# A change to a kernel

A Trainium2 kernel in raw Bass. Each change is traced through the code before it is run; then its result is given, and at the end why.

## The inputs

The reference program's inputs, by name, type and shape:

~~~text
x: float32 [3125, 128]
src: int32 [53125]
dst: int32 [53125]
edge_attr_4: float32 [53125, 4]
edge_type_64: int32 [53125]
L0_gnn_W_w: float32 [128, 128]
L0_gnn_W_b: float32 [128]
L0_gnn_a_w: float32 [4, 64]
L0_gnn_a_b: float32 [4]
L1_gnn_W: float32 [128, 128]
L2_gnn_agg_W: float32 [128, 128]
L2_gnn_agg_b: float32 [128]
L2_gnn_edge_W1: float32 [4, 128]
L2_gnn_edge_b1: float32 [128]
L2_gnn_edge_W2: float32 [128, 1]
L2_gnn_edge_b2: float32 [1]
L2_gnn_upd_W1: float32 [256, 128]
L2_gnn_upd_b1: float32 [128]
L2_gnn_upd_W2: float32 [128, 128]
L2_gnn_upd_b2: float32 [128]
L2_gnn_ln_g: float32 [128]
L2_gnn_ln_b: float32 [128]
L2_gnn_res_W: float32 [128, 128]
L3_gnn_W_self: float32 [128, 128]
L3_gnn_b_self: float32 [128]
L3_gnn_W_msg: float32 [128, 128]
L3_gnn_b_msg: float32 [128]
L3_gnn_rel_emb: float32 [64, 128]
~~~

## The kernel

This version passes the check below. Parts that the changes do not touch are left out, as marked.

~~~python
import concourse.bass as bass
from concourse import mybir
from contextlib import ExitStack
fp32 = mybir.dt.float32
bf16 = mybir.dt.bfloat16
i32 = mybir.dt.int32
ALU = mybir.AluOpType
ACT = mybir.ActivationFunctionType
AX = mybir.AxisListType.X
PE_E = mybir.EngineType.PE
P = 128
F = 128
H = 4
FH = F // H
# ... lines 15 to 24 left out
KB = 3
# ... lines 26 to 32 left out
def gnn_kernel(nc, ins, out):
    N = ins["x"].shape[0]
    E = ins["src"].shape[0]
    NB = -(-N // P)
# ... lines 37 to 39 left out
    NG = NCH // U
    NIT = NG // R
    GE = U * P
    FULLP = E // GE
    REM = E - FULLP * GE
    NWIN = 2 * NB - 1
    BANKS = -(-NB // 4)
    ABANKS = (NWIN - 1) // 7 + 1
    NSLOT = NWIN + ABANKS - 1
# ... lines 49 to 57 stand in the diff
    tab += [nc.dram_tensor(f"tab{n}", (NN, F), fp32, kind="Internal").ap() for n in (1, 2, 3)]
    win_d = nc.dram_tensor("win_d", (1, NCH), fp32, kind="Internal").ap()
    rel_d = nc.dram_tensor("rel_d", (1, NCH * P), bf16, kind="Internal").ap()
    typ_d = nc.dram_tensor("typ_d", (1, NCH * P), bf16, kind="Internal").ap()
    ctx = ExitStack()
    with ctx:
        def sb(name, shape, dt=fp32):
            return ctx.enter_context(nc.sbuf_tensor(name, shape, dt))
        def sem(name):
            return ctx.enter_context(nc.semaphore(name))
        X = sb("X", [P, NB, F])
# ... lines 69 to 74 left out
        T1 = sb("T1", [P, NB, F])
        nx = sb("nx", [P, max(NB * F, GE * 4)])
        NX = nx[:, 0:NB * F].rearrange("p (b f) -> p b f", f=F)
        attr = nx[:, 0:GE * 4]
        T1f = T1[:, :, :].rearrange("p b f -> p (b f)")
# ... lines 80 to 121 left out
        Wu2 = sb("Wu2", [F, F])
# ... lines 123 to 133 left out
        aw = sb("aw", [P, H, 2, FH])
# ... lines 135 to 145 left out
        lng = sb("lng", [P, F])
# ... lines 147 to 186 left out
        rden = sb("rden", [P, NB, H])
# ... lines 188 to 190 left out
        mean = sb("mean", [P, NB])
        rstd = sb("rstd", [P, NB])
# ... lines 193 to 202 left out
        PS = ctx.enter_context(nc.psum_tensor("PS", [P, 4096], fp32))
        B7 = PS[:, 3584:4096]
# ... lines 205 to 244 left out
        xt_ready = sem("xt_ready")
        mm0 = sem("mm0")
        mm0_used = sem("mm0_used")
        mm2 = sem("mm2")
        mm2_used = sem("mm2_used")
        silu2 = sem("silu2")
        table_ready = [sem(f"table_ready{n}") for n in range(4)]
        norm_act = sem("norm_act")
# ... lines 253 to 258 stand in the diff
        xr_used = sem("xr_used")
        upx = sem("upx")
        upx_used = sem("upx_used")
        up1_sum = sem("up1_sum")
        var_ready = sem("var_ready")
        std_ready = sem("std_ready")
        wself_in = sem("wself_in")
        wself_ready = sem("wself_ready")
# ... lines 267 to 304 left out
        up1 = sem("up1")
        up1_act = sem("up1_act")
        up2 = sem("up2")
        post3 = sem("post3")
        out_done = sem("out_done")
        passed = sem("passed")
        g_ready = sem("g_ready")
        g_idx_ready = sem("g_idx_ready")
# ... lines 313 to 319 stand in the diff
        def row(v):
# ... lines 321 to 329 stand in the diff
            g = eng.value_load(npass_i[0:1, 1:2], min_val=0, max_val=1)
            return n, g
        @block.sync
        def _(sp):
            sp.wait_ge(padded, 1)
            if NB > 1:
                sp.dma_start(X[:, 0:NB - 1, :], ins["x"][0:(NB - 1) * P, :].rearrange("(b p) f -> p b f", p=P)).then_inc(x_in, 16)
            sp.dma_start(X[0:LASTR, NB - 1, :], ins["x"][(NB - 1) * P:N, :]).then_inc(x_in, 16)
            for dst, src in [(W0[:, 0:F], ins["W_w"]), (aw[:, :, :, :].rearrange("p h t f -> p (h t f)"), row(ins["a_w"].rearrange("h f -> (h f)"))),
                             (b0[:, 0:F], row(ins["W_b"])), (ab[:, :], row(ins["a_b"]))]:
                sp.dma_start(dst, src).then_inc(w0_in, 16)
            sp.wait_ge(padded, 3)
            for k, name in enumerate(("src", "dst", "typ")):
# ... lines 343 to 352 left out
            loads = [
# ... lines 354 to 358 left out
                (Wu2[:, :], ins["upd_W2"]), (bu2[:, :], row(ins["upd_b2"])), (lng[:, :], row(ins["ln_g"])),
# ... lines 360 to 364 left out
            assert len(loads) == W_LOADS
            for dst, src in loads:
                sp.dma_start(dst, src).then_inc(w_in, 16)
            sp.wait_ge(lists_ready, 3)
            sp.dma_start(win_d.rearrange("o (g u) -> (o g) u", u=U), cwin[0:NG, :]).then_inc(lists_out, 16)
            sp.dma_start(typ_d.rearrange("o (g j) -> (o g) j", j=GE), typ_b[0:NG, :]).then_inc(lists_out, 16)
            sp.wait_ge(lists_out, 32)
            sp.dma_start(winB[:, :], win_d.to_broadcast([P, NCH])).then_inc(lists_in, 16)
# ... lines 373 to 392 stand in the diff
                        sp.dma_start(idx[:, r * U:(r + 1) * U], srcT[:, r * U:(r + 1) * U]).then_inc(idx_in[r], 16)
                    npass, _ = passes_of(sp)
                with sp.Fori(0, npass) as ps:
                    k = L // 3
                    def row_load(turn, it, r):
                        sp.wait_ge(row_free[k], turn * R + (r + 1))
                        sp.dma_start(rowB[:, r, :], (rel_d, typ_d)[k][:, bass.ds(it * (R * GE) + r * GE, GE)].to_broadcast([P, GE])).then_inc(row_in[k][r], 16)
                    if L == 0:
# ... lines 401 to 403 left out
                        sp.sem_inc(passed, 1)
# ... lines 405 to 407 left out
                    def iteration(it, last):
                        turn = ps * NIT + it
                        for r in range(R):
                            sp.wait_ge(idx_used[L], turn * R + (r + 1))
                            sp.dma_start(idx[:, r * U:(r + 1) * U],
                                         srcT[:, bass.ds(it * (R * U) + (R + r) * U, U)]).then_inc(idx_in[r], 16)
                            if L in (0, 3):
                                if r < R - 2:
                                    row_load(turn, it, r + 2)
                                elif not last:
                                    row_load(turn + 1, it + 1, r + 2 - R)
# ... lines 419 to 430 stand in the diff
            nc.gpsimd.iota(m16_i[:, :], pattern=[[0, P // 16], [1, 16]], base=0, channel_multiplier=0).then_inc(iotas, 1)
            nc.gpsimd.iota(pcol_i[:, :], pattern=[[0, 1]], base=0, channel_multiplier=1).then_inc(iotas, 1)
            nc.gpsimd.memset(attr[:, :], 0.0).then_inc(pool_pads, 1)
            nc.gpsimd.memset(nd[:, :, :], 0.0).then_inc(pool_pads, 1)
            nc.gpsimd.memset(wr[:, :, :, :], 1.0).then_inc(pool_pads, 1)
            nc.gpsimd.memset(den[:, :, :], 0.0).then_inc(pool_pads, 1)
            nc.gpsimd.memset(ar[:, :], 1.0).then_inc(pool_pads, 1)
            nc.gpsimd.memset(zeros[:, :], 0.0).then_inc(pool_pads, 1)
            def gather(L, turn, loads):
                width = ROW0 if L == 0 else F
                for r in range(R):
                    pool.wait_ge(slot_free[L], turn * R + (r + 1))
                    pool.wait_ge(idx_in[r], loads * 16 + 16)
                    pool.sem_inc(passed, 1)
                    for u in range(U):
                        s = r * U + u
# ... lines 447 to 453 stand in the diff
                with pool.Fori(0, NB * NCH) as n:
                    pool.wait_ge(g_idx_ready, n + 1)
# ... lines 456 to 475 stand in the diff
                else:
                    with pool.Fori(0, npass * NIT) as turn:
                        gather(L, turn, pool.snap(npass * (L * NIT) + turn))
        @block.scalar
        def _(act):
            act.wait_ge(w0_tr, 1)
            nc.scalar.copy(W0T, B7[:, 0:F]).then_inc(w0_cp, 1)
            act.wait_ge(w0_tr, 2)
            nc.scalar.copy(W0[:, F:KW], B7[:, 0:2 * H]).then_inc(w0_cp, 1)
            for i in range(BANKS):
                act.wait_ge(xt_tr, i + 1)
                nc.scalar.copy(XT[:, cols(i)], PS[:, cols(i)]).then_inc(xt_ready, 1)
            def columns(i):
                return PS[:, i * 512:i * 512 + U * P].rearrange("p (u g) -> p u g", u=U)[:, :, 0:NG]
# ... lines 490 to 508 left out
                    act.wait_ge(t_ready, g + 1)
                    nc.scalar.activation(wr[:, r, :, 0:H], tt[:, r, :, :], ACT.Exp).then_inc(w_ready, 1)
                    act.wait_ge(part_dve, g * 2 + 1)
                    nc.scalar.copy(p[:, 16:32], left[:, :]).then_inc(part_act, 1)
                    act.wait_ge(part_act, g * 2 + 2)
                    nc.scalar.copy(p[:, 48:80], p[:, 0:32]).then_inc(dup_done, 1)
                    nc.scalar.copy(p[:, 80:96], p[:, 0:16]).then_inc(dup_done, 1)
            def normalise(n, dst):
                for h, (b0_, b1_) in enumerate(((0, HNB), (HNB, NB))):
# ... lines 518 to 525 stand in the diff
                o = nc.scalar.activation(T1[:, b, :], ident[:, :], ACT.Copy, scale=rc[:, b:b + 1])
            o.then_inc(rc_diag, 1)
            normalise(1, X)
            for i in range(BANKS):
                act.wait_ge(rc_bc, i + 1)
                nc.scalar.copy(rcB[:, cols(i)], PS[:, cols(i)]).then_inc(rc_cp, 1)
            act.wait_ge(part_dve, npass * (NIT * R * 2))
            act.wait_ge(dup_done, npass * (NIT * R * 2))
            act.sem_inc(passed, 1)
# ... lines 535 to 539 left out
                    act.wait_ge(attr_tr, g + 1)
                    nc.scalar.copy(arT[0:ATK, :], B7[0:ATK, 0:HALF].bitcast(bf16)).then_inc(attr_T, 1)
                    act.wait_ge(hid_mm, g + 1)
                    act.wait_ge(hid_free, g + 1)
                    nc.scalar.activation(hid[:, :, :].rearrange("p u f -> p (u f)"), B7, ACT.Silu).then_inc(hid_act, 1)
            act.wait_ge(hid_free, npass * (NIT * R) + 1)
            nc.scalar.activation(ew[:, :], ew[:, :], ACT.Sigmoid, bias=be2[:, 0:1]).then_inc(ew_ready, 1)
            normalise(2, X)
            for i in range(BANKS):
# ... lines 549 to 555 stand in the diff
            for i in range(BANKS):
                act.wait_ge(up1_sum, i + 1)
                nc.scalar.activation(T1f[:, cols(i)], T1f[:, cols(i)], ACT.Silu).then_inc(up1_act, 1)
            normalise(3, T1)
            normalise(4, X)
            normalise(5, X)
        @block.vector
        def _(dve):
            done = [0]
# ... lines 565 to 569 left out
            def loose(instr):
                done[0] += 1
                instr.then_inc(dve_order, 1)
                return done[0]
            def settle():
                dve.wait_ge(dve_order, done[0])
            for L in range(2):
                dve.sem_inc(row_free[L], R)
            dve.sem_inc(bank7_free, 1)
            dve.sem_inc(vals_ready[1], 1)
            dve.sem_inc(hid_free, 1)
            V.memset(X[:, NB - 1, :], 0.0).then_inc(padded, 1)
# ... lines 582 to 600 left out
            loose(V.scalar_tensor_tensor(pmod[:, :], ptmp[:, :], -float(NREL), pcol[:, :], ALU.mult, ALU.add))
            settle()
            dve.sem_inc(consts, 1)
            dve.wait_ge(w0_in, 16 * W0_LOADS)
            for half in range(2):
                v = aw[:, :, 1 - half, :]
                loose(V.tensor_tensor(hv[:, half, :].rearrange("p (h f) -> p h f", h=H), ident[:, :].rearrange("p (h f) -> p h f", h=H), v, ALU.mult))
                loose(V.tensor_tensor(hv[:, 2 + half, :].rearrange("p (h f) -> p h f", h=H), b0[:, 0:F].rearrange("p (h f) -> p h f", h=H), v, ALU.mult))
            settle()
# ... lines 610 to 623 left out
            tmp = T1f[0:NG, 0:GE]
            link(V.scalar_tensor_tensor(tmp, edge_f[0:NG, 1, :], 0.5 * PAD_DST, edge_f[0:NG, 1, :], ALU.is_lt, ALU.mult))
            link(V.tensor_reduce(cmax[0:NG, :], tmp.rearrange("p (u j) -> p u j", u=U), AX, ALU.max))
            link(V.scalar_tensor_tensor(cspan[0:NG, :], cwin[0:NG, :], -float(HALF), cmax[0:NG, :], ALU.mult, ALU.add))
            link(V.tensor_scalar(cspan[0:NG, :], cspan[0:NG, :], float(P), None, ALU.is_ge))
            link(V.tensor_reduce(viol[0:NG, :], cspan[0:NG, :], AX, ALU.max))
            def copy_xt(L):
                for i in range(BANKS):
                    dve.wait_ge(xt_tr, BANKS * L + i + 1)
                    V.tensor_copy(XT[:, cols(i)], PS[:, cols(i)]).then_inc(xt_ready, 1)
            for i in range(KGROUPS):
                if i == KGROUPS - 2:
# ... lines 636 to 640 left out
                b = range(KB * i, min(KB * (i + 1), NB))
                q = PS[:, i % 7 * 512:i % 7 * 512 + KW * len(b)].rearrange("p (b k) -> p b k", k=KW)
                s = slice(b[0], b[-1] + 1)
                loose(V.tensor_tensor(T0[:, s, :], q[:, :, 0:ROW0], b0[:, 0:ROW0].unsqueeze(1).to_broadcast([P, len(b), ROW0]), ALU.add))
                V.tensor_tensor(sd[:, s, :], q[:, :, ROW0:KW], b0[:, ROW0:KW].unsqueeze(1).to_broadcast([P, len(b), H]), ALU.add).then_inc(mm0_used, 1)
            dve.wait_ge(mm0_used, KGROUPS)
# ... lines 647 to 649 left out
            link(V.tensor_scalar(ext[:, H:2 * H], ext[:, H:2 * H], -1.0, None, ALU.mult))
            dve.sem_inc(ext_ready, 1)
            dve.wait_ge(ext_tr, 1)
            link(V.tensor_reduce(exc[:, :], B7[0:2 * H, 0:P], AX, ALU.max))
            V.tensor_scalar(exq[:, :], ident[0:2 * H, 0:2 * H], exc[:, 0:1], None, ALU.mult).then_inc(ext_diag, 1)
# ... lines 655 to 661 left out
            link(V.tensor_tensor(isfast[:, :], bad[:, :], rng1[:, :], ALU.mult))
            link(V.tensor_scalar(gen[:, :], isfast[:, :], -1.0, 1.0, ALU.mult, ALU.add))
            loose(V.tensor_scalar(npass_f[:, 0:1], gen[:, :], float(NB - 1), 1.0, ALU.mult, ALU.add))
            loose(V.tensor_copy(npass_f[:, 1:2], gen[:, :]))
            loose(V.tensor_scalar(pstep[:, :], gen[:, :], 2.0, None, ALU.mult))
            link(V.tensor_copy(mx[:, :, :], exB[:, 0:H].unsqueeze(1).to_broadcast([P, NB, H])))
            V.tensor_copy(npass_i[:, :], npass_f[:, :]).then_inc(npass_ready, 1)
            def places(ps):
                V.tensor_scalar(cwinc[0:NG, :], cwin[0:NG, :], isfast[0:NG, 0:1], pb[0:NG, 0:1], ALU.mult, ALU.add).then_inc(place_step, 1)
                dve.wait_ge(place_step, ps * 2 + 1)
                r3 = T1f[0:NG, 0:GE].rearrange("p (u j) -> p u j", u=U)
                V.scalar_tensor_tensor(r3, cwinc[0:NG, :].unsqueeze(2).to_broadcast([NG, U, P]), -float(HALF),
                                       edge_f[0:NG, 1, :].rearrange("p (u j) -> p u j", u=U), ALU.mult, ALU.add).then_inc(place_step, 1)
                dve.wait_ge(place_step, ps * 2 + 2)
                V.tensor_scalar(relc[0:NG, :], T1f[0:NG, 0:GE], -1.0, float(P), ALU.max, ALU.min).then_inc(relc_ready, 1)
# ... lines 677 to 679 left out
            with dve.If(general == 1):
# ... lines 681 to 684 left out
                with dve.Fori(0, NB) as w:
                    with dve.Fori(0, NCH) as c:
# ... lines 687 to 690 left out
                        V.tensor_scalar(g_ohm[:, :], g_oh[:, :], BIG, -BIG, ALU.mult, ALU.add).then_inc(g_ready, 1)
                        dve.wait_ge(g_got, n * 16 + 16)
                        for h in range(H):
                            V.tensor_scalar(g_dg[:, h, :], ident[:, :], g_row[:, F + h:F + h + 1], None, ALU.mult).then_inc(g_ready, 1)
# ... lines 695 to 701 left out
            def leaky(dst, src):
                link(V.scalar_tensor_tensor(dst, src, SLOPE, src, ALU.mult, ALU.max))
# ... lines 704 to 706 left out
            dve.sem_inc(node_ready, 1)
            link(V.tensor_tensor(zz[:, :, :], sd[:, :, :], ss, ALU.add))
            leaky(wself[:, :, :], zz[:, :, :])
            V.tensor_tensor(wself[:, :, :], wself[:, :, :], nodeE[:, :, H:2 * H], ALU.subtract).then_inc(wself_in, 1)
# ... lines 711 to 726 left out
            settle()
            link(V.tensor_copy(nd3[:, :, 0, :], nd[:, :, :]))
            link(V.tensor_tensor(ndr[:, :, :], nd[:, :, :], nd3[:, :, 0, :], ALU.subtract))
            link(V.tensor_copy(nd3[:, :, 1, :], ndr[:, :, :]))
            link(V.tensor_tensor(nd3[:, :, 2, :], ndr[:, :, :], nd3[:, :, 1, :], ALU.subtract))
            dve.sem_inc(nd_ready, 1)
            dve.wait_ge(lists_in, 16)
            def set_pass(L, ps):
                base = ps * PASS_STEPS
                chain = pass_set[L]
                V.tensor_scalar(winc[:, :], winB[:, :], isfast[:, 0:1], pb[:, 0:1], ALU.mult, ALU.add).then_inc(chain, 1)
                dve.wait_ge(chain, base + 1)
                V.scalar_tensor_tensor(relT[:, :], winc[:, :], -float(HALF), dstT[:, :], ALU.mult, ALU.add).then_inc(chain, 1)
# ... lines 740 to 742 left out
                V.tensor_scalar(slot_i[:, :], win_i[:, :], 37.0, None, ALU.mult).then_inc(chain, 1)
# ... lines 744 to 748 left out
                dve.sem_inc(passed, 1)
            def one_hot(L, it, r, weighted=False):
                for u in range(U):
                    c = it * (R * U) + (r * U + u)
                    o = V.tensor_scalar(oh[:, r * U + u, :], iota[:, :], relT[:, bass.ds(c, 1)],
                                        ew[:, bass.ds(c, 1)] if weighted else None,
                                        ALU.is_equal, *([ALU.mult] if weighted else []))
                o.then_inc(oh_ready[L], 1)
            with dve.Fori(0, npass) as ps:
                dve.wait_ge(slot_free[0], ps * (NIT * R) + R)
                set_pass(0, ps)
                def masks(it, r):
# ... lines 761 to 766 left out
                    dve.sem_inc(row_free[0], 1)
                def iteration(it, last):
                    turn = ps * NIT + it
                    for r in range(R):
                        g = turn * R + r
                        dve.wait_ge(got[0][r], turn * (16 * U) + 16 * U)
                        dve.sem_inc(idx_used[0], 1)
# ... lines 774 to 780 left out
                        V.scalar_tensor_tensor(lz[:, r, :, :], z[:, r, :, :], SLOPE, z[:, r, :, :], ALU.mult, ALU.max).then_inc(lz_done, 1)
                        dve.wait_ge(lz_done, g + 1)
                        V.tensor_tensor(lz[:, r, :, :], lz[:, r, :, :], dn[:, r, :, H:2 * H], ALU.subtract).then_inc(t_sub, 1)
# ... lines 784 to 788 left out
                        V.tensor_tensor(left[:, :], e, p[:, 0:16], ALU.subtract).then_inc(part_dve, 1)
                        if r + 1 < R:
                            masks(it, r + 1)
                        elif not last:
# ... lines 793 to 795 left out
                        V.tensor_tensor(v, v, wr[:, r, :, 0:H].unsqueeze(3).to_broadcast([P, U, H, FH]), ALU.mult).then_inc(vals_ready[0], 1)
                        dve.wait_ge(part_act, g * 2 + 2)
                        dve.wait_ge(part_dve, g * 2 + 1)
                        V.tensor_tensor(p[:, 32:48], left[:, :], p[:, 16:32], ALU.subtract).then_inc(part_dve, 1)
# ... lines 800 to 807 left out
            def read_sums(L, op, other):
                if ABANKS > 1:
                    hi = PS[:, 0:512 * ABANKS].rearrange("p (k n) -> p k n", n=512)
                    link(V.tensor_copy(shared[:, 1:ABANKS, :], hi[:, 1:ABANKS, 0:SHARED]))
                    link(V.tensor_tensor(hi[:, 0:ABANKS - 1, STRIDE:512], hi[:, 0:ABANKS - 1, STRIDE:512], shared[:, 1:ABANKS, :], ALU.add))
                for k in range(ABANKS):
                    n0 = STRIDE * k + (SHARED if k else 0)
                    n1 = min(STRIDE * k + 512, NN)
                    c = PS[:, n0 + SHARED * k:n1 + SHARED * k]
# ... lines 817 to 829 left out
            settle()
            for k in range(ABANKS):
                a0 = 7 * k + 1 - k % 2
                n = len(range(a0, min(7 * k + 7, NWIN), 2))
                if n:
                    b0_ = a0 // 2
                    f = sdn[:, a0 + k:a0 + k + 2 * n - 1:2, :]
                    lo, hi = den[0:HALF, b0_ + 1:b0_ + 1 + n, :], den[HALF:P, b0_:b0_ + n, :]
                    loose(V.tensor_tensor(lo, lo, f[0:HALF], ALU.add))
                    loose(V.tensor_tensor(hi, hi, f[HALF:P], ALU.add))
            settle()
            link(V.tensor_tensor(rden[:, :, :], den[:, :, 0:H], wself[:, :, :], ALU.add))
            link(V.reciprocal(rden[:, :, :], rden[:, :, :]))
            link(V.tensor_scalar(rc[:, :], den[:, :, H], 1.0, None, ALU.max))
            loose(V.tensor_scalar(cnt[:, :], den[:, :, H], 1.0, None, ALU.min))
            link(V.reciprocal(rc[:, :], rc[:, :]))
            dve.sem_inc(cnt_ready, 1)
            def psum4(i):
                return PS[:, cols(i)].rearrange("p (b f) -> p b f", f=F)
            norms = [0]
            def pipeline(banks, steps):
                marks = {}
                for t in range(banks[0], banks[-1] + len(steps)):
# ... lines 853 to 863 stand in the diff
                return m
            def normalise(dst, *steps):
                norms[0] += 1
# ... lines 867 to 873 stand in the diff
                    loose(V.tensor_tensor(mb[:, s], st[:, s, 2], st[:, s, 5], ALU.add))
                    settle()
                    loose(V.tensor_scalar(mean[:, s], mean[:, s], 0.5, None, ALU.mult))
# ... lines 877 to 899 stand in the diff
            for k, n in enumerate((48, 80, 96)):
                loose(V.tensor_scalar(psel[:, k:k + 1], pcol[:, :], float(n), None, ALU.is_lt))
            settle()
            link(V.tensor_tensor(psel[:, 2:3], psel[:, 2:3], psel[:, 1:2], ALU.subtract))
            link(V.tensor_tensor(psel[:, 1:2], psel[:, 1:2], psel[:, 0:1], ALU.subtract))
            for k in range(3):
                loose(V.scalar_tensor_tensor(psel[:, k:k + 1], pcol[:, :], float(ATT + k), psel[:, k:k + 1], ALU.is_equal, ALU.add))
            def two_parts(src, p1, p2):
                link(V.tensor_copy(p1, src))
                link(V.tensor_tensor(src, src, p1, ALU.subtract))
                link(V.tensor_copy(p2, src))
                link(V.tensor_tensor(src, src, p2, ALU.subtract))
# ... lines 912 to 914 left out
            link(V.tensor_scalar(We1b[:, :], ohT[:, 0, :], psel[:, 0:1], None, ALU.mult))
            link(V.scalar_tensor_tensor(We1b[:, :], ohT[:, 1, :], psel[:, 1:2], We1b[:, :], ALU.mult, ALU.add))
            link(V.scalar_tensor_tensor(We1b[:, :], We1, psel[:, 2:3], We1b[:, :], ALU.mult, ALU.add))
# ... lines 918 to 922 left out
            dve.sem_inc(parts_ready, 1)
# ... lines 924 to 935 left out
            with dve.Fori(0, npass) as ps:
# ... lines 937 to 941 left out
                def iteration1(it, last):
                    for r in range(R):
# ... lines 944 to 946 left out
                        elif not last:
                            masks1(it + 1, 0)
                        dve.wait_ge(hid_act, g + 1)
                        V.tensor_tensor(hid[:, :, :], hid[:, :, :], We2[:, :].unsqueeze(1).to_broadcast([P, U, F]), ALU.mult).then_inc(prod_done, 1)
                        dve.wait_ge(prod_done, g + 1)
                        V.tensor_reduce(ew[:, bass.ds(it * (R * U) + r * U, U)], hid[:, :, :], AX, ALU.add).then_inc(hid_free, 1)
                masks1(0, 0)
                with dve.Fori(0, NIT - 1) as it:
                    iteration1(it, False)
                iteration1(NIT - 1, True)
            dve.wait_ge(slot_free[1], npass * (NIT * R) + R)
            read_sums(1, ALU.add, XT)
# ... lines 959 to 965 stand in the diff
                s = slice(b[0], b[-1] + 1)
                dve.wait_ge(mm2, i + 1)
                V.tensor_tensor(NX[:, s, :], psum4(i), bagg[:, :].unsqueeze(1).to_broadcast([P, len(b), F]), ALU.add).then_inc(mm2_used, 1)
            for i in range(BANKS):
                dve.wait_ge(silu2, i + 1)
                dve.wait_ge(xr, i + 1)
                V.tensor_tensor(NX[:, nodes(i), :], psum4(i), bu2[:, :].unsqueeze(1).to_broadcast([P, len(blocks(i)), F]), ALU.add).then_inc(xr_used, 1)
            dve.wait_ge(xr_used, BANKS)
            loose(V.tensor_tensor(X[:, :, :], X[:, :, :], lnb[:, :].unsqueeze(1).to_broadcast([P, NB, F]), ALU.add))
            dve.wait_ge(ew_ready, 1)
            reset_pass()
# ... lines 977 to 996 stand in the diff
            def self_part(i):
                dve.wait_ge(xr, BANKS + i + 1)
                V.tensor_tensor(NX[:, nodes(i), :], psum4(i), bias3[:, nodes(i), :], ALU.add).then_inc(xr_used, 1)
            for i in range(BANKS):
                self_part(i)
            dve.wait_ge(xr_used, 2 * BANKS)
            loose(V.tensor_tensor(NX[:, :, :], NX[:, :, :], X[:, :, :], ALU.add))
            reset_pass()
            with dve.Fori(0, npass) as ps:
                dve.wait_ge(slot_free[3], ps * (NIT * R) + R)
                set_pass(3, ps)
                def masks3(it, r):
# ... lines 1009 to 1014 left out
                    dve.sem_inc(row_free[1], 1)
                def iteration3(it, last):
                    turn = ps * NIT + it
                    for r in range(R):
                        if r + 1 < R:
                            masks3(it, r + 1)
                        elif not last:
                            masks3(it + 1, 0)
                        dve.wait_ge(got[3][r], turn * (16 * U) + 16 * U)
                        dve.sem_inc(idx_used[3], 1)
                        dve.wait_ge(rel_ready, turn * R + (r + 1))
                        v = vals[:, r * U:(r + 1) * U, 0:F]
                        V.tensor_tensor(v, v, B7.rearrange("p (u f) -> p u f", u=U), ALU.add).then_inc(vals_ready[1], 1)
                masks3(0, 0)
                with dve.Fori(0, NIT - 1) as it:
                    iteration3(it, False)
                iteration3(NIT - 1, True)
            dve.wait_ge(slot_free[3], npass * (NIT * R) + R)
            read_sums(3, ALU.mult, rcB)
# ... lines 1034 to 1040 stand in the diff
            for L in range(4):
                pe.sem_inc(slot_free[L], R)
            pe.wait_ge(consts, 1)
# ... lines 1044 to 1053 stand in the diff
            def dense(dst_sem, ready, terms):
                for i in range(BANKS):
                    for s, before, ahead, most in ready:
                        pe.wait_ge(s, before + min(i + 1 + ahead, most))
                    for b in blocks(i):
                        for k, (lhs, rhs) in enumerate(terms):
                            o = T.matmul(PS[:, b * P:(b + 1) * P], lhs[:, b * P:(b + 1) * P], rhs,
                                         start=k == 0, stop=k == len(terms) - 1)
                    o.then_inc(dst_sem, 1)
            def zero_banks(n=7):
                for i in range(n):
                    T.matmul(PS[:, i * 512:(i + 1) * 512], zeros[0:1, 0:P], zeros[0:1, :], start=True, stop=False, skip_group_check=True)
            pe.wait_ge(w0_in, 16 * W0_LOADS)
            T.transpose(B7[:, 0:F], W0[:, 0:F], ident[:, :]).then_inc(w0_tr, 1)
            pe.wait_ge(w0_cp, 1)
            pe.wait_ge(heads_ready, 1)
            T.matmul(B7[:, 0:2 * H], W0T, A[:, :], start=True, stop=True).then_inc(w0_tr, 1)
            pe.wait_ge(x_in, 16 * (1 + (NB > 1)))
            x_transposed(0)
            def list_columns(k, bank):
                for u in range(U):
                    o = T.transpose(PS[:, bank * 512 + u * P:bank * 512 + u * P + NG], edge_f[0:NG, k, u * P:(u + 1) * P], ident[0:NG, 0:NG])
# ... lines 1076 to 1079 left out
            for i in range(KGROUPS):
                b = range(KB * i, min(KB * (i + 1), NB))
                pe.wait_ge(xt_ready, max(b[-1] // 4, min(i, BANKS - 1)) + 1)
                if i >= 7:
                    pe.wait_ge(mm0_used, i - 6)
                for k, n in enumerate(b):
                    o = T.matmul(PS[:, i % 7 * 512 + k * KW:i % 7 * 512 + (k + 1) * KW], XT[:, n * P:(n + 1) * P], W0[:, :], start=True, stop=True)
# ... lines 1087 to 1091 left out
            T.transpose(B7[0:2 * H, 0:P], ext[:, :], ident[:, :]).then_inc(ext_tr, 1)
            pe.wait_ge(ext_diag, 1)
            T.matmul(B7[:, 0:2 * H], ones[0:2 * H, :], exq[:, :], start=True, stop=True)
            T.matmul(B7[:, 2 * H:2 * H + 1], ones[:, :], viol[:, :], start=True, stop=True).then_inc(ext_bc, 1)
            pe.wait_ge(mm0_used, KGROUPS)
            pe.wait_ge(attr_in, 16 * (1 + (REM > 0)))
            av = attr[:, :].rearrange("p (u j k) -> p u k j", u=U, k=4)
            for k in range(4):
                for u in range(U):
                    o = T.transpose(PS[:, k * 512 + u * P:k * 512 + u * P + NG], av[0:NG, u, k, :], ident[0:NG, 0:NG])
# ... lines 1102 to 1104 left out
            T.transpose(B7[:, 0:P], Wmr[:, :], ident[:, :])
            T.transpose(B7[:, P:2 * P], Wsr[:, :], ident[:, :]).then_inc(wt_tr, 1)
            pe.wait_ge(wt_used, 1)
            npass, general = passes_of(pe)
            with pe.If(general == 1):
                with pe.Fori(0, NB) as w, pe.Fori(0, NCH) as c:
                    n = pe.snap(w * NCH + c)
                    pe.wait_ge(g_ready, n * 8 + w + 8)
                    T.matmul(B7, g_oh[:, :], g_dg[:, :, :].rearrange("p h e -> p (h e)"), start=True, stop=False)
                    T.matmul(B7, g_ohm[:, :], ident4[:, :, :].rearrange("p h e -> p (h e)"), start=False, stop=True).then_inc(g_mm, 1)
            pe.wait_ge(node_ready, 1)
            T.matmul(B7[:, 0:NB * 2 * H], swap[:, :], nodeE[:, :, :].rearrange("p b k -> p (b k)"), start=True, stop=True).then_inc(node_sw, 1)
# ... lines 1117 to 1127 left out
            def scatter(r, u, w):
                s = r * U + u
                return T.matmul(PS[:, bass.ds(w * HALF, P)], vals[:, s, 0:F], oh[:, s, :],
                                start=False, stop=False, skip_group_check=True)
            with pe.Fori(0, npass) as ps:
                pe.wait_ge(pass_set[0], ps * PASS_STEPS + PASS_STEPS)
                pe.sem_inc(passed, 1)
                def fetch(it, r, wins):
# ... lines 1136 to 1138 left out
                    for u in range(U):
                        o = T.matmul(B7[:, NDP0 + u * NDP:NDP0 + (u + 1) * NDP], ohT[:, r % R, u * P:(u + 1) * P],
                                     ndf[:, bass.ds(wins[u] * NDP, NDP)], start=False, stop=False, skip_group_check=True)
                    o.then_inc(sd_ready, 1)
                def iteration(it, last):
                    wins = slots(it, 0 if last else 1)
                    for r in range(R):
# ... lines 1146 to 1154 left out
                        for u in range(U):
                            o = T.matmul(DENP[:, bass.ds(wins[r][u] * DW, DW)], oh[:, r * U + u, :], wr[:, r, u, :],
# ... lines 1157 to 1164 left out
            T.matmul(B7[:, 0:NSLOT * DW], swap[:, :], D[:, :, :].rearrange("p w k -> p (w k)"), start=True, stop=True).then_inc(den_sw, 1)
            for i in range(BANKS):
                pe.wait_ge(acc_read, min(i + 2, ABANKS))
                for b in blocks(i):
                    o = T.transpose(PS[:, b * P:(b + 1) * P], AG[:, b * P:(b + 1) * P], ident[:, :])
# ... lines 1170 to 1172 left out
            for u in range(U):
                T.matmul(B7[:, u * F:(u + 1) * F], S[:, u, :], eW1[:, :], start=True, stop=False)
                o = T.matmul(B7[:, u * F:(u + 1) * F], S1[:, :], eb1[:, :], start=False, stop=True)
            o.then_inc(we1_mm, 1)
            pe.wait_ge(rc_diag, 1)
            pe.wait_ge(xt_ready, BANKS * 2)
            for i in range(BANKS):
                for b in blocks(i):
                    o = T.matmul(PS[:, b * P:(b + 1) * P], ones[:, :], T1[:, b, :], start=True, stop=True)
                o.then_inc(rc_bc, 1)
            pe.wait_ge(rc_cp, BANKS)
            zero_banks()
            pe.wait_ge(parts_ready, 1)
            with pe.Fori(0, npass) as ps:
                pe.wait_ge(pass_set[1], ps * PASS_STEPS + PASS_STEPS)
                pe.sem_inc(passed, 1)
                with pe.Fori(0, NIT) as it:
                    turn = pe.snap(ps * NIT + it)
                    wins = slots(it)
                    for r in range(R):
                        g = turn * R + r
                        pe.wait_ge(attr_cp, g + 1)
                        T.transpose(B7[:, 0:HALF].bitcast(bf16), ar[:, :], identb[:, :]).then_inc(attr_tr, 1)
                        pe.wait_ge(oh_ready[1], g + 1)
                        pe.wait_ge(got[1][r], turn * (16 * U) + 16 * U)
                        pe.sem_inc(idx_used[1], 1)
                        scatter(r, 0, wins[r][0])
                        pe.wait_ge(attr_T, g + 1)
                        T.matmul(B7, arT[0:ATK, :], We1b[0:ATK, :], start=True, stop=True).then_inc(hid_mm, 1)
# ... lines 1202 to 1204 left out
            dense(post1, [(acc_read, ABANKS, 1, ABANKS)], [(AG, W1[:, :])])
            x_transposed(2)
            dense(mm2, [(xt_ready, BANKS * 2, 0, BANKS)], [(XT, Wagg[:, :])])
            dense(xr, [(mm2_used, 0, 0, BANKS)], [(XT, Wres[:, :])])
            for i in range(BANKS):
                pe.wait_ge(xr_used, i + 1)
                T.matmul(PS[:, cols(i)], Wu1[:, 0, :], XT[:, cols(i)], start=True, stop=True).then_inc(upx, 1)
            pe.wait_ge(upx_used, BANKS)
            zero_banks()
            with pe.Fori(0, npass) as ps:
                pe.wait_ge(pass_set[2], ps * PASS_STEPS + PASS_STEPS)
                pe.sem_inc(passed, 1)
                with pe.Fori(0, NIT) as it:
                    turn = pe.snap(ps * NIT + it)
                    wins = slots(it)
                    for r in range(R):
                        pe.wait_ge(oh_ready[2], turn * R + (r + 1))
                        pe.wait_ge(got[2][r], turn * (16 * U) + 16 * U)
                        pe.sem_inc(idx_used[2], 1)
# ... lines 1224 to 1233 stand in the diff
            zero_banks()
            pe.wait_ge(ew_ready, 1)
            pe.sem_inc(passed, 1)
            with pe.Fori(0, npass) as ps:
                pe.wait_ge(pass_set[3], ps * PASS_STEPS + PASS_STEPS)
                pe.sem_inc(passed, 1)
                def relations(turn, r):
                    pe.wait_ge(ohT_ready[1], turn * R + (r + 1))
                    pe.wait_ge(vals_ready[1], turn * R + (r + 1))
                    for u in range(U):
                        for k in range(2):
                            o = T.matmul(B7[:, u * F:(u + 1) * F], ohT[:, r % R, u * P:(u + 1) * P], relb[:, k, :], start=k == 0, stop=k == 1)
# ... lines 1246 to 1262 left out
            dense(post3, [(acc_read, ABANKS * 3, 1, ABANKS)], [(AG, WmT[:, :])])
_INS = {'x': 'x', 'src': 'src', 'dst': 'dst', 'attr': 'edge_attr_4', 'typ': 'edge_type_64',
# ... lines 1265 to 1285 left out
~~~

## The check

Each version is built for the chip and then run in the instruction-level simulator with its race detector on. The run must end, and the outputs must be finite and agree with the reference within bounds. A version can fail by a data race, a semaphore race, a deadlock, NaN or inf, wrong values, a read of memory that it has not written, or a refusal by the build. The simulator fills memory that was never written with NaN and refuses most reads of bytes that still belong to an earlier tile.

## Change 1, to the kernel above

~~~diff
--- before.py
+++ after.py
@@ -49,9 +49,15 @@
     assert BANKS <= 7 and ABANKS <= 7 and NG <= P and NWIN * 37 < 7 * 256 + 37 and NB > 1
     HBANK = (BANKS + 1) // 2
     HNB = min(4 * HBANK, NB)
+    QBANK = HBANK // 2
+    QNB = 4 * QBANK
     KGROUPS = -(-NB // KB)
     def blocks(i):
         return range(4 * i, min(4 * i + 4, NB))
+    def nodes(i):
+        return slice(blocks(i)[0], blocks(i)[-1] + 1)
+    def piece_of(i):
+        return 0 if i < QBANK else 1 if i < HBANK else 2
     def cols(i):
         return slice(blocks(i)[0] * P, (blocks(i)[-1] + 1) * P)
     tab = [nc.dram_tensor("tab0", (NN, ROW0), fp32, kind="Internal").ap()]
@@ -253,6 +259,9 @@
         norm_dve = sem("norm_dve")
         scale_ready = sem("scale_ready")
         wk_ready = sem("wk_ready")
+        div_done = sem("div_done")
+        x_added = sem("x_added")
+        g_done = sem("g_done")
         cnt_ready = sem("cnt_ready")
         bias3_step = sem("bias3_step")
         xr = sem("xr")
@@ -313,7 +322,9 @@
         g_got = sem("g_got")
         g_mm = sem("g_mm")
         block = ctx.enter_context(nc.Block())
-        ACT_REST = (NB - HNB) // 2
+        ACT1 = range(0, HNB - 3)
+        ACT2 = range(NB - (NB - HNB) // 2, NB)
+        assert QNB <= ACT1[-1]
         PASS_STEPS = 7
         W_LOADS = 21
         W0_LOADS = 4
@@ -321,9 +332,11 @@
             return v.rearrange("(o f) -> o f", o=1).to_broadcast([P, v.shape[0]])
         def col(v):
             return v.rearrange("(f o) -> f o", o=1)
-        def norm_wait(eng, n):
-            eng.wait_ge(norm_act, 2 * n)
-            eng.wait_ge(norm_dve, n)
+        def norm_wait(eng, n, piece=2):
+            eng.wait_ge(norm_act, 3 * n - 2 + piece)
+            if piece:
+                eng.wait_ge(norm_dve, 2 * n - 2 + piece)
+        PIECES = [(0, QNB), (QNB, HNB), (HNB, NB)]
         def passes_of(eng):
             eng.wait_ge(npass_ready, 1)
             n = eng.value_load(npass_i[0:1, 0:1], min_val=1, max_val=NB)
@@ -373,20 +386,14 @@
             for L in range(4):
                 rows = {0: T0[:, :, :], 1: X[:, :, :], 2: T1[:, :, :], 3: X[:, :, :]}[L]
                 t = tab[L].rearrange("(b p) f -> p b f", p=P)
-                if L == 0:
-                    sp.wait_ge(mm0_used, -(-HNB // KB))
-                elif L == 2:
-                    sp.wait_ge(silu2, HBANK)
-                else:
-                    sp.wait_ge(norm_act, 2 * (L if L == 1 else 4) - 1)
-                sp.dma_start(t[:, 0:HNB, :], rows[:, 0:HNB, :]).then_inc(table_ready[L], 16)
-                if L == 2:
-                    sp.wait_ge(silu2, BANKS)
-                elif L:
-                    norm_wait(sp, L if L == 1 else 4)
-                else:
-                    sp.wait_ge(mm0_used, KGROUPS)
-                sp.dma_start(t[:, HNB:NB, :], rows[:, HNB:NB, :]).then_inc(table_ready[L], 16)
+                for piece, (b0_, b1_) in enumerate(PIECES):
+                    if L == 0:
+                        sp.wait_ge(mm0_used, -(-b1_ // KB))
+                    elif L == 2:
+                        sp.wait_ge(silu2, -(-b1_ // 4))
+                    else:
+                        norm_wait(sp, L if L == 1 else 4, piece)
+                    sp.dma_start(t[:, b0_:b1_, :], rows[:, b0_:b1_, :]).then_inc(table_ready[L], 16)
                 if L == 0:
                     sp.wait_ge(edge_tr_used, 1)
                     for r in range(R):
@@ -419,12 +426,12 @@
                     with sp.Fori(0, NIT - 1) as it:
                         iteration(it, False)
                     iteration(NIT - 1, True)
-            sp.wait_ge(norm_act, 2 * 5 - 1)
-            sp.dma_start(out[0:HNB * P, :].rearrange("(b p) f -> p b f", p=P), X[:, 0:HNB, :]).then_inc(out_done, 16)
-            norm_wait(sp, 5)
-            sp.dma_start(out[HNB * P:(NB - 1) * P, :].rearrange("(b p) f -> p b f", p=P), X[:, HNB:NB - 1, :]).then_inc(out_done, 16)
+            for piece, (b0_, b1_) in enumerate(PIECES):
+                norm_wait(sp, 5, piece)
+                b1_ = min(b1_, NB - 1)
+                sp.dma_start(out[b0_ * P:b1_ * P, :].rearrange("(b p) f -> p b f", p=P), X[:, b0_:b1_, :]).then_inc(out_done, 16)
             sp.dma_start(out[(NB - 1) * P:N, :], X[0:LASTR, NB - 1, :]).then_inc(out_done, 16)
-            sp.wait_ge(out_done, 16 * 3)
+            sp.wait_ge(out_done, 16 * 4)
         @block.gpsimd
         def _(pool):
             nc.gpsimd.iota(iota_i[:, :], pattern=[[1, P]], base=0, channel_multiplier=0).then_inc(iotas, 1)
@@ -447,7 +454,7 @@
                         nc.gpsimd.indirect_dma_start(
                             vals[:, s, 0:width], None, tab[L],
                             bass.IndirectOffsetOnAxis(ap=idx[:, s:s + 1], axis=0)).then_inc(got[L][r], 16)
-            pool.wait_ge(table_ready[0], 32)
+            pool.wait_ge(table_ready[0], 16 * len(PIECES))
             gather(0, 0, 0)
             npass, general = passes_of(pool)
             with pool.If(general == 1):
@@ -456,20 +463,29 @@
                     pool.sem_inc(passed, 1)
                     nc.gpsimd.indirect_dma_start(g_row[:, :], None, tab[0],
                                                  bass.IndirectOffsetOnAxis(ap=g_idx[:, 0:1], axis=0)).then_inc(g_got, 16)
+            G = nc.gpsimd
             for L in range(4):
                 if L == 1:
-                    G = nc.gpsimd
                     pool.wait_ge(wself_ready, 1)
                     G.tensor_tensor(NX.rearrange("p b (h f) -> p b h f", h=H), T0[:, :, 0:F].rearrange("p b (h f) -> p b h f", h=H),
                                     wself[:, :, :].unsqueeze(3).to_broadcast([P, NB, H, FH]), ALU.mult).then_inc(wk_ready, 1)
                     pool.wait_ge(wk_ready, 1)
+                    for i in range(BANKS):
+                        pool.wait_ge(div_done, i + 1)
+                        G.tensor_tensor(NX[:, nodes(i), :], NX[:, nodes(i), :], X[:, nodes(i), :], ALU.add).then_inc(x_added, 1)
+                if L == 2:
                     pool.wait_ge(cnt_ready, 1)
                     G.tensor_tensor(bias3[:, :, :], cnt[:, :].unsqueeze(2).to_broadcast([P, NB, F]),
                                     bmsg[:, :].unsqueeze(1).to_broadcast([P, NB, F]), ALU.mult).then_inc(bias3_step, 1)
                     pool.wait_ge(bias3_step, 1)
                     G.tensor_tensor(bias3[:, :, :], bias3[:, :, :],
                                     bself[:, :].unsqueeze(1).to_broadcast([P, NB, F]), ALU.add).then_inc(bias3_step, 1)
-                pool.wait_ge(table_ready[L], 32)
+                if L == 3:
+                    for i in range(BANKS):
+                        norm_wait(pool, 3, piece_of(i))
+                        G.tensor_tensor(T1[:, nodes(i), :], T1[:, nodes(i), :],
+                                        lng[:, :].unsqueeze(1).to_broadcast([P, len(blocks(i)), F]), ALU.mult).then_inc(g_done, 1)
+                pool.wait_ge(table_ready[L], 16 * len(PIECES))
                 if L == 0:
                     with pool.Fori(1, npass * NIT) as turn:
                         gather(0, turn, turn)
@@ -518,8 +534,10 @@
                     act.wait_ge(var_ready, 2 * n - 1 + h)
                     nc.scalar.activation(rstd[:, b0_:b1_], mb[:, b0_:b1_], ACT.Sqrt).then_inc(std_ready, 1)
                     act.wait_ge(scale_ready, 2 * n - 1 + h)
-                    for b in range(b0_ if h == 0 else NB - ACT_REST, b1_):
+                    for b in (ACT1, ACT2)[h]:
                         o = nc.scalar.activation(dst[:, b, :], NX[:, b, :], ACT.Identity, bias=shift[:, b:b + 1], scale=rstd[:, b:b + 1])
+                        if b == QNB - 1:
+                            o.then_inc(norm_act, 1)
                     o.then_inc(norm_act, 1)
             act.wait_ge(cnt_ready, 1)
             for b in range(NB):
@@ -549,7 +567,7 @@
                 act.wait_ge(mm2_used, i + 1)
                 b = blocks(i)
                 nc.scalar.activation(T1[:, b[0]:b[-1] + 1, :], NX[:, b[0]:b[-1] + 1, :], ACT.Silu).then_inc(silu2, 1)
-            act.wait_ge(table_ready[2], 32)
+            act.wait_ge(table_ready[2], 16 * len(PIECES))
             for i in range(BANKS):
                 act.wait_ge(upx, i + 1)
                 nc.scalar.activation(T1f[:, cols(i)], PS[:, cols(i)], ACT.Identity, bias=bu1[:, 0:1]).then_inc(upx_used, 1)
@@ -853,11 +871,9 @@
                     for k in reversed(range(len(steps))):
                         i = t - k
                         if banks[0] <= i <= banks[-1]:
-                            if k:
+                            if k and marks[i, k - 1]:
                                 dve.wait_ge(dve_order, marks[i, k - 1])
                             marks[i, k] = steps[k](i)
-            def nodes(i):
-                return slice(blocks(i)[0], blocks(i)[-1] + 1)
             def stats(i):
                 for b in blocks(i):
                     m = loose(V.bn_stats(st[:, b, :], NX[:, b, :]))
@@ -867,7 +883,7 @@
                 n = norms[0]
                 for h, banks in enumerate((range(HBANK), range(HBANK, BANKS))):
                     s = slice(HNB * h, (HNB, NB)[h])
-                    pipeline(banks, steps + (stats,))
+                    pipeline(banks, steps)
                     settle()
                     loose(V.tensor_tensor(ma[:, s], st[:, s, 1], st[:, s, 4], ALU.subtract))
                     loose(V.tensor_tensor(mean[:, s], st[:, s, 1], st[:, s, 4], ALU.add))
@@ -877,23 +893,31 @@
                     link(V.tensor_tensor(ma[:, s], ma[:, s], ma[:, s], ALU.mult))
                     link(V.scalar_tensor_tensor(mb[:, s], ma[:, s], 0.25 * F, mb[:, s], ALU.mult, ALU.add))
                     V.tensor_scalar(mb[:, s], mb[:, s], 1.0 / F, LN_EPS, ALU.mult, ALU.add).then_inc(var_ready, 1)
+                    if h:
+                        for b in range(ACT1[-1] + 1, HNB):
+                            o = V.tensor_scalar(dst[:, b, :], NX[:, b, :], mean[:, b:b + 1], rstd[:, b:b + 1], ALU.subtract, ALU.mult)
+                        o.then_inc(norm_dve, 1)
                     dve.wait_ge(std_ready, 2 * n - 1 + h)
                     link(V.reciprocal(rstd[:, s], rstd[:, s]))
                     V.scalar_tensor_tensor(shift[:, s], mean[:, s], -1.0, rstd[:, s], ALU.mult, ALU.mult).then_inc(scale_ready, 1)
-                for b in range(HNB, NB - ACT_REST):
-                    loose(V.tensor_scalar(dst[:, b, :], NX[:, b, :], mean[:, b:b + 1], rstd[:, b:b + 1], ALU.subtract, ALU.mult))
-                settle()
-                dve.sem_inc(norm_dve, 1)
+                for b in range(HNB, ACT2[0]):
+                    o = V.tensor_scalar(dst[:, b, :], NX[:, b, :], mean[:, b:b + 1], rstd[:, b:b + 1], ALU.subtract, ALU.mult)
+                o.then_inc(norm_dve, 1)
             def add_own(i):
                 dve.wait_ge(back, i + 1)
                 return loose(V.tensor_tensor(NX[:, nodes(i), :], psum4(i), NX[:, nodes(i), :], ALU.add))
             def divide(i):
                 h4 = NX[:, nodes(i), :].rearrange("p b (h f) -> p b h f", h=H)
-                return loose(V.tensor_tensor(h4, h4, rden[:, nodes(i), :].unsqueeze(3).to_broadcast([P, len(blocks(i)), H, FH]), ALU.mult))
-            def add_x(i):
-                return loose(V.tensor_tensor(NX[:, nodes(i), :], NX[:, nodes(i), :], X[:, nodes(i), :], ALU.add))
+                V.tensor_tensor(h4, h4, rden[:, nodes(i), :].unsqueeze(3).to_broadcast([P, len(blocks(i)), H, FH]), ALU.mult).then_inc(div_done, 1)
+            def pause(i):
+                pass
+            def stats_after(sem_):
+                def step(i):
+                    dve.wait_ge(sem_, i + 1)
+                    return stats(i)
+                return step
             dve.wait_ge(wk_ready, 1)
-            normalise(X, add_own, divide, add_x)
+            normalise(X, add_own, divide, pause, stats_after(x_added))
             copy_xt(1)
             for u in range(U):
                 V.tensor_scalar(S[:, u, 0:ATT], m16[:, 0:ATT], -4.0 * u, pcol[0:4, 0:1], ALU.add, ALU.is_equal).then_inc(sel_ready, 1)
@@ -959,7 +983,7 @@
             def relu_add(i):
                 dve.wait_ge(post1, i + 1)
                 return loose(V.scalar_tensor_tensor(NX[:, nodes(i), :], psum4(i), 0.0, X[:, nodes(i), :], ALU.max, ALU.add))
-            normalise(X, relu_add)
+            normalise(X, relu_add, stats)
             copy_xt(2)
             for i in range(BANKS):
                 b = blocks(i)
@@ -977,20 +1001,23 @@
             plain_loop(2)
             dve.wait_ge(slot_free[2], npass * (NIT * R) + R)
             read_sums(2, ALU.mult, rcB)
-            for i in range(BANKS):
+            def hidden_sum(i):
                 dve.wait_ge(up1, i + 1)
                 V.tensor_tensor(T1f[:, cols(i)], PS[:, cols(i)], T1f[:, cols(i)], ALU.add).then_inc(up1_sum, 1)
+            def hidden_ahead(i):
+                for k in range(i + 2, BANKS if i == HBANK - 1 else i + 3):
+                    if i < HBANK:
+                        hidden_sum(k)
             def add_update(i):
                 dve.wait_ge(up2, i + 1)
                 return loose(V.tensor_tensor(NX[:, nodes(i), :], psum4(i), NX[:, nodes(i), :], ALU.add))
-            normalise(T1, add_update)
-            def times_g(i):
-                dve.wait_ge(norm_act, 2 * 3 - 1 + i // HBANK)
-                return loose(V.tensor_tensor(T1[:, nodes(i), :], T1[:, nodes(i), :],
-                                             lng[:, :].unsqueeze(1).to_broadcast([P, len(blocks(i)), F]), ALU.mult))
+            for i in range(2):
+                hidden_sum(i)
+            normalise(T1, hidden_ahead, add_update, stats)
             def add_xb(i):
+                dve.wait_ge(g_done, i + 1)
                 return loose(V.tensor_tensor(NX[:, nodes(i), :], T1[:, nodes(i), :], X[:, nodes(i), :], ALU.add))
-            normalise(X, times_g, add_xb)
+            normalise(X, add_xb, stats)
             copy_xt(3)
             dve.wait_ge(bias3_step, 2)
             norm_wait(dve, 4)
@@ -1034,7 +1061,7 @@
             def add_message(i):
                 dve.wait_ge(post3, i + 1)
                 return loose(V.tensor_tensor(NX[:, nodes(i), :], psum4(i), NX[:, nodes(i), :], ALU.add))
-            normalise(X, add_message)
+            normalise(X, add_message, stats)
         @block.tensor
         def _(pe):
             T = nc.tensor
@@ -1044,10 +1071,8 @@
             def x_transposed(L):
                 n = {0: 0, 1: 1, 2: 2, 3: 4}[L]
                 for i in range(BANKS):
-                    if n and i == 0:
-                        pe.wait_ge(norm_act, 2 * n - 1)
-                    if n and i == HBANK:
-                        norm_wait(pe, n)
+                    if n and i in (0, QBANK, HBANK):
+                        norm_wait(pe, n, piece_of(i))
                     for b in blocks(i):
                         o = T.transpose(PS[:, b * P:(b + 1) * P], X[:, b, :], ident[:, :])
                     o.then_inc(xt_tr, 1)
@@ -1224,10 +1249,18 @@
                         for u in range(U):
                             o = scatter(r, u, wins[r][u])
                         o.then_inc(slot_free[2], 1)
-            for i in range(BANKS):
+            def hidden(i):
                 pe.wait_ge(acc_read, ABANKS * 2 + min(i + 2, ABANKS))
                 T.matmul(PS[:, cols(i)], Wu1[:, 1, :], AG[:, cols(i)], start=True, stop=True).then_inc(up1, 1)
-            dense(up2, [(up1_act, 0, 0, BANKS)], [(T1f, Wu2[:, :])])
+            for i in range(2):
+                hidden(i)
+            for i in range(BANKS):
+                if i + 2 < BANKS:
+                    hidden(i + 2)
+                pe.wait_ge(up1_act, i + 1)
+                for b in blocks(i):
+                    o = T.matmul(PS[:, b * P:(b + 1) * P], T1f[:, b * P:(b + 1) * P], Wu2[:, :], start=True, stop=True)
+                o.then_inc(up2, 1)
             x_transposed(3)
             dense(xr, [(xt_ready, BANKS * 3, 0, BANKS)], [(XT, WsT[:, :])])
             pe.wait_ge(xr_used, 2 * BANKS)
~~~

### Trace

1. The diff, hunk by hunk.
 - Constants `QBANK`, `QNB`; `nodes` and `piece_of` at kernel scope.
 - New semaphores `div_done`, `x_added`, `g_done`.
 - `ACT1`, `ACT2`, an assert, `norm_wait` by piece, `PIECES`.
 - SP: table stores and output stores in three pieces; `out_done` total 64.
 - Pool: `table_ready` total 48; adds X to NX at L == 1; bias3 moves to L == 2; multiplies T1 by `lng` at L == 3.
 - ACT normalise: two `norm_act` increments in the first half, one in the second; `table_ready[2]` at 48.
 - DVE: `pipeline` accepts steps without marks; three blocks of the first half normalised by DVE; `divide` signals Pool; the hidden sums are folded into normalise 3; times_g goes.
 - PE: `x_transposed` waits by piece; `hidden` two banks ahead of up2.

2. Sizes. The asserts give BANKS <= 7 and NWIN < 50, so NB <= 25. For a trial NB = 20: BANKS 5, HBANK 3, HNB 12, QBANK 1, QNB 4, ACT1 0..8, ACT2 16..19. `QNB <= ACT1[-1]` is 4 <= 8, so block 3 and block 8 each carry one increment and no instruction carries two.

3. Do the counts match `norm_wait`? Per normalise, `norm_act` rises by 3, so for n = 1 the pieces need 1, 2, 3; for n = 3 they need 7, 8, 9; for n = 5 they need 13, 14, 15. `norm_dve` rises by 2: after blocks 9..11, then after 12..15. Pieces 1 and 2 need 2n-1 and 2n. Piece 0 (blocks 0..3) is written by ACT alone. Exact.

4. `o.then_inc(norm_dve, 1)` replaces a settle, so later DVE reads of dst need another fence. ScalarE/VectorE queues are FIFO, but the Trainium skill's VectorE page warns that a same-engine read after write is not safe without a semaphore. After normalise 1 and 2, `copy_xt` waits for every `xt_tr`, and PE issued the last bank only after `norm_wait(pe, n, 2)`. After 3, `add_xb` waits on `g_done`, behind `norm_wait(pool, 3, piece_of(i))`. After 4 stands `norm_wait(dve, 4)`. After 5 only SP reads, behind `norm_wait`. Each is fenced.

5. The moved DVE blocks read `mean` and `rstd` of the first half while ACT runs Sqrt on the second. The columns are disjoint. First-half `rstd` was finished by `link(V.reciprocal(...))` and `mean` was settled. The next Sqrt on that half waits for a later `var_ready`, issued behind these reads. Could normalise 4 overwrite first-half `mean` or `shift` early? Its `add_xb` for the last first-half bank needs `g_done` HBANK, hence norm_act 8 and norm_dve 5: both engines have finished that half. For the second half, `g_done` BANKS implies piece 2.

6. Normalise 1 pipeline: add_own, divide, pause, stats. `divide(i)` waits on add_own's mark and returns None; `if k and marks[i, k - 1]` skips the wait for pause and stats. Is stats then unordered? It waits `x_added >= i + 1`, and Pool waited `div_done >= i + 1` before its add. For bank 0: add_own at t=0, divide at t=1, stats at t=3. The last first-half bank 2 has divide at t=3 and stats at t=5. Pool needs nothing from DVE after div_done, so there is no cycle. Pool wrote NX behind `wk_ready`, which it waits on itself.

7. X in normalise 1: Pool reads X bank by bank while ACT writes X in place. ACT's first half starts after `scale_ready`, which follows stats on banks 0..2 and hence x_added 3; Pool may still read banks 3 and 4, which are other blocks. The second half follows x_added 5. Disjoint or ordered.

8. Pool's operands. NX, X, T1, `lng`, `cnt` and `bmsg` are SBUF; no PSUM operand appears, as the PSUM page requires for GpSimd. Who loads `lng` for Pool? SP does, through `w_in`, and Pool does not wait on `w_in` in the printed lines. Pool waits on norm_act of normalise 3; ACT got there through `scale_ready` from DVE, which had used w_in weights (`bagg`, `bu2`) long before. The `w_in` wait itself lies in left-out lines. The bias3 move still precedes `dve.wait_ge(bias3_step, 2)`: Pool reaches L == 2 before the layer 2 gathers, and its inputs are ready by then.

9. T1 at L == 3: Pool multiplies bank 0 once norm_act is 7. ACT then writes blocks 4..8, and DVE 9..11, both outside bank 0. Banks 1 and 2 use piece 1, the rest piece 2. `add_xb(i)` reads after `g_done`. Table 3 needs normalise 4, which needs only these products; Pool issues them before `table_ready[3]`. No circular wait.

10. The hidden interleave. PE: hidden 0, 1; then at i=0 hidden 2 and up2 0; at i=1 hidden 3, up2 1; at i=2 hidden 4, up2 2; then up2 3, 4. DVE: sums 0, 1; t=0 sum 2; t=1 add_update 0, sum 3; t=2 stats waits for nothing new before add_update 1, then sum 4 (`range(4, 5)` as i == HBANK-1). With reversed order at t=2, stats(0) comes first, on its mark. Does a sum wait for a PE step blocked on DVE? Sum 3 needs hidden 3, which follows up2 0, which needs up1_act 1 from sum 0: done. Sum 4 needs hidden 4 behind up2 1, from sum 1: done. With BANKS 7, sums 5 and 6 need up1_act 4 at most, from sum 3, already issued. All sums precede `var_ready`, so ACT finishes its Silu loop before normalise(3).

11. Banks and T1 there: up2 i overwrites PSUM bank i after up1_act i+1, hence after the DVE sum read it. hidden i+2 and DVE's add_update i touch different banks. `hidden` keeps its `acc_read` wait. Normalise 3 writes T1 first-half blocks that PE read for up2; add_update waited on up2 for all those banks. The later T1f banks are other blocks, ordered by the second half.

12. `x_transposed` at banks 0, QBANK, HBANK waits pieces 0, 1, 2; PSUM banks written under pieces 0 and 1 were read by DVE before that half's stats. SP: L = 0 waits ceil(b1/3) groups, L = 2 waits 1, 3, 5 silus, ending at KGROUPS and BANKS. All printed `table_ready` waits use 48. Output: three piece DMAs plus the last block give 64.

13. Weighing: no fault emerges. The riskiest new access is Pool's in-place T1 product beside ACT and DVE still normalising T1; `norm_wait(pool, 3, piece_of(i))` with disjoint banks closes it. Remaining doubt lies in the left-out waits. The forecast is a pass.

Verdict before the run: it passes the check (chance of passing: 84 in 100).

### Result

The version passed the check.

## Why change 1 passed

A near version deadlocked:

~~~text
DeadlockException: Deadlock detected!
simulate(): machine quiescent with 51 timeline(s) still parked — deadlock:
  core 0 I-1584: parked on SemWait { wait: SyncWait { sync_type: semaphore, id: 161, ant_name: Some("up1_sum"), wait_mode: sem_ge_imm, wait_value: Some(7), wait_reg: None }, receive_overhead_ns: 8 }
  core 0 I-3429: parked on SemWait { wait: SyncWait { sync_type: semaphore, id: 163, ant_name: Some("std_ready"), wait_mode: sem_ge_imm, wait_value: Some(5), wait_reg: None }, receive_overhead_ns: 7 }
[cut]
~~~

From that version to this one:

~~~diff
--- before.py
+++ after.py
@@ -1006,6 +1006,7 @@
                 V.tensor_tensor(T1f[:, cols(i)], PS[:, cols(i)], T1f[:, cols(i)], ALU.add).then_inc(up1_sum, 1)
             def hidden_ahead(i):
-                if i + 2 < BANKS:
-                    hidden_sum(i + 2)
+                for k in range(i + 2, BANKS if i == HBANK - 1 else i + 3):
+                    if i < HBANK:
+                        hidden_sum(k)
             def add_update(i):
                 dve.wait_ge(up2, i + 1)
~~~

The place that could most easily have broken is normalise 3, whose pipeline now also issues the hidden sums. ACT runs its whole loop of `act.wait_ge(up1_sum, i + 1)` before `normalise(3, T1)`, where the Sqrt raises `std_ready`. DVE waits `std_ready` at `2 * n - 1 + h`, which is 5 for n = 3 and the first half, before it starts the second half's banks. So every hidden sum must be issued by the end of the first half's pipeline. This rule comes from the code.

The near version's message waits for `up1_sum` 7 and `std_ready` 5. The first makes BANKS 7, hence HBANK 4, and with the printed assert NB 25. There `hidden_ahead` issued only `hidden_sum(i + 2)`: banks 0 to 3 gave sums 2 to 5, and sum 6 waited for bank 4, behind `std_ready`. ACT waited for that sum, DVE for ACT's Sqrt.

Now `range(i + 2, BANKS if i == HBANK - 1 else i + 3)` is range(5, 7) at bank 3, so sums 5 and 6 both precede `var_ready`. PE can feed them: `hidden(6)` stands behind up2 3, which needs `up1_act` 4, from sum 3, already issued.

On a chip. No chip run of this version is shown, and a pass in the simulator leaves that open.

The trace in hindsight. Step 10 decided it: it ran the interleave, used `i == HBANK-1`, checked BANKS 7 and concluded that all sums precede `var_ready`, so ACT can finish its Silu loop. 

Step 13 named the Pool product as the riskiest access, while the near version broke at the hidden sums that step 10 had closed. Step 8 rested on left-out lines for the `w_in` wait, and guessed that the bias3 inputs are ready. The pass settles both doubts for this run in the simulator only. The near version's message also shows that BANKS is 7, not the trial value 5.

To carry over. When work is folded into a half-by-half pipeline, check that everything another engine must finish before its answer is issued ahead of the first half's wait for that answer, counting at the real number of banks.
